# Raw Bass graph layer: earlier in-place turning of the kept adjacency panels beside the first product, and a reordered VectorE normalisation tail in the last row block

A Trainium2 kernel in raw Bass, reviewed for correctness before it was run.

## The reference

~~~python
import numpy as np
import jax
import jax.numpy as jnp
def _softmax(x, axis=-1):
    return jax.nn.softmax(x, axis=axis)
def _gelu(x):
    return jax.nn.gelu(x, approximate=True)
def _silu(x):
    return jax.nn.silu(x)
def _sigmoid(x):
    return jax.nn.sigmoid(x)
def _layernorm(x, axis=-1, eps=1e-05):
    m = jnp.mean(x, axis=axis, keepdims=True)
    v = jnp.var(x, axis=axis, keepdims=True)
    return (x - m) / jnp.sqrt(v + eps)
def _scatter_add(tgt, idx, src, axis=0):
    return tgt.at[idx].add(src)
def _segment_sum(src, seg, n):
    return jax.ops.segment_sum(src, seg, n)
kernel_name = 'mk_adj_resnorm_d1_adj_r2_19b1af'
def setup_inputs(seed: int=0):
    np.random.seed(seed)
    _w = jnp.asarray
    def _rec_inputs():
        import jax
        import jax.numpy as jnp
        _gk = jax.random.key(seed)
        x = 0.0001732 + 1 * jax.random.normal(jax.random.fold_in(_gk, 1), (5120, 64), jnp.float32)
        _a = jax.random.bernoulli(jax.random.fold_in(_gk, 2), 0.00078125, (5120, 5120))
        _a = jnp.logical_or(_a, jnp.swapaxes(_a, -1, -2))
        _a = jnp.logical_or(_a, jnp.eye(5120, dtype=bool))
        _af = _a.astype(jnp.float32)
        _af = _af * jax.random.uniform(jax.random.fold_in(_gk, 3), (5120, 5120), jnp.float32, 0.05, 0.02)
        adj = _af
        return (x, adj)
    x, adj = _rec_inputs()
    def _L0_gnn_setup():
        import jax, jax.numpy as jnp
        import numpy as np
        N_USERS = 2048
        N_ITEMS = 3072
        EMB = 64
        LN_EPS = 1e-05
        key = jax.random.key(seed)
        ks = jax.random.split(key, 10)
        N = N_USERS + N_ITEMS
        ego = jax.random.normal(ks[0], (N, EMB), jnp.float32)
        adj = (jax.random.uniform(ks[1], (N, N), jnp.float32) < 0.01).astype(jnp.float32) * 0.02
        xav = float(np.sqrt(6.0 / (EMB + EMB)))
        W_u = jax.random.uniform(ks[2], (EMB, EMB), jnp.float32, -xav, xav)
        W_i = jax.random.uniform(ks[3], (EMB, EMB), jnp.float32, -xav, xav)
        diag_u = jax.random.uniform(ks[4], (N_USERS,), jnp.float32, 0.99, 1.01)
        diag_i = jax.random.uniform(ks[5], (N_ITEMS,), jnp.float32, 0.99, 1.01)
        par_u = jax.random.uniform(ks[6], (2,), jnp.float32, 0.0, 0.99)
        par_i = jax.random.uniform(ks[7], (2,), jnp.float32, 0.0, 0.99)
        ln_gamma = jnp.ones((EMB,), jnp.float32)
        ln_beta = jnp.zeros((EMB,), jnp.float32)
        return {'ego_embeddings': ego, 'adj': adj, 'W_u': W_u, 'diag_u': diag_u, 'par_u': par_u, 'W_i': W_i, 'diag_i': diag_i, 'par_i': par_i, 'ln_gamma': ln_gamma, 'ln_beta': ln_beta}
    _L0_gnn_all = _L0_gnn_setup()
    _L0_gnn_in = {k: v for k, v in _L0_gnn_all.items() if k in ('W_u', 'diag_u', 'par_u', 'W_i', 'diag_i', 'par_i', 'ln_gamma', 'ln_beta')}
    del _L0_gnn_all
    return {'x': x, 'adj': adj, 'L0_gnn_W_u': _L0_gnn_in['W_u'], 'L0_gnn_diag_u': _L0_gnn_in['diag_u'], 'L0_gnn_par_u': _L0_gnn_in['par_u'], 'L0_gnn_W_i': _L0_gnn_in['W_i'], 'L0_gnn_diag_i': _L0_gnn_in['diag_i'], 'L0_gnn_par_i': _L0_gnn_in['par_i'], 'L0_gnn_ln_gamma': _L0_gnn_in['ln_gamma'], 'L0_gnn_ln_beta': _L0_gnn_in['ln_beta']}
def reference(x, adj, L0_gnn_W_u, L0_gnn_diag_u, L0_gnn_par_u, L0_gnn_W_i, L0_gnn_diag_i, L0_gnn_par_i, L0_gnn_ln_gamma, L0_gnn_ln_beta):
    import jax
    import jax.numpy as jnp
    def _L0_gnn_ref(ego_embeddings, adj, W_u, diag_u, par_u, W_i, diag_i, par_i, ln_gamma, ln_beta):
        import jax, jax.numpy as jnp
        import numpy as np
        N_USERS = 2048
        N_ITEMS = 3072
        EMB = 64
        LN_EPS = 1e-05
        nu = diag_u.shape[0]
        res = ego_embeddings
        ego_u = ego_embeddings[:nu]
        ego_i = ego_embeddings[nu:]
        u = par_u[0] * par_u[1] * (diag_u[:, None] * ego_u @ W_u) + ego_u
        i = par_i[0] * par_i[1] * (diag_i[:, None] * ego_i @ W_i) + ego_i
        e = jnp.concatenate([u, i], axis=0)
        h = adj @ (adj.T @ e)
        mu = jnp.mean(h, axis=-1, keepdims=True)
        var = jnp.var(h, axis=-1, keepdims=True)
        out = (h - mu) * jax.lax.rsqrt(var + LN_EPS) * ln_gamma + ln_beta + res
        return out
    x = _layernorm(x + _L0_gnn_ref(x, adj, L0_gnn_W_u, L0_gnn_diag_u, L0_gnn_par_u, L0_gnn_W_i, L0_gnn_diag_i, L0_gnn_par_i, L0_gnn_ln_gamma, L0_gnn_ln_beta), axis=-1)
    return x
_drawn_inputs = setup_inputs
def setup_inputs(seed=0):
    import zlib
    import numpy as np
    out = dict(_drawn_inputs(seed))
    spreads = {'L0_gnn_ln_gamma': (1.0, 0.2), 'L0_gnn_ln_beta': (0.0, 0.1)}
    factors = {'L0_gnn_diag_u': 8.0, 'L0_gnn_W_i': 6.067, 'L0_gnn_diag_i': 8.0}
    for name, (base, spread) in spreads.items():
        noise = np.random.default_rng([zlib.crc32(name.encode()), seed]).standard_normal(out[name].shape)
        drawn = base * np.exp(spread * noise) if base else spread * noise
        out[name] = jnp.asarray(drawn.astype(out[name].dtype))
    for name, factor in factors.items():
        out[name] = (out[name] * factor).astype(out[name].dtype)
    return out
~~~

## The kernel before

This version passed the check below.

~~~python
from contextlib import ExitStack
import concourse.bass as bass
from concourse import mybir
F32 = mybir.dt.float32
ALU = mybir.AluOpType
ACT = mybir.ActivationFunctionType
P = 128
Q = 32
SLABS = 4
EPS = 1e-05
def gnn_layer(nc, x, adj, weights, diags, vectors, constants, n_users, out):
    N, D = x.shape
    NT = N // P
    NU = n_users // P
    KEPT = 8
    RINGED = NT - KEPT
    SLAB = N // SLABS
    BANKS = N // 2 // 512
    PIECE = N // BANKS
    GROUPS = SLAB // P
    PG = 2
    PIECES = GROUPS // PG
    ROWS = 256
    R = ROWS // Q
    NBLOCKS = N // ROWS
    TPB = ROWS // P
    NB = RINGED // TPB
    S = 3
    TW = 4 * ROWS
    BESIDE = ([(0, n) for n in range(7)], [(0, n) for n in range(7, 10)] + [(1, n) for n in range(4)],
              [(1, n) for n in range(4, 10)])
    ROUNDS = KEPT // 2
    TURNS = {3: range(0, 3), 4: range(3, 7), 5: range(7, 11), 6: range(11, 15), 7: range(15, 20)}
    EARLY = 2
    PP = 5
    AFTER = {0: (), 2: (0, 2), 3: (0, 2, 4), 4: (0, 1, 2, 4), 5: (0, 1, 2, 3, 4)}
    assert D == 64 and NB == 3 * ROUNDS + 4 and KEPT + (KEPT - EARLY) * PP == NT - 2
    with ExitStack() as ctx:
        def sb(name, shape):
            return ctx.enter_context(nc.sbuf_tensor(name, shape, F32))
        def sem(name):
            return ctx.enter_context(nc.semaphore(name))
        t_at = S * PG * P * R
        y_at = t_at + S * TW
        y_width = 2 * BANKS * 4 * D
        ring = sb("ring", [P, y_at + y_width])
        y_sb = ring[:, y_at:y_at + y_width]
        assert BANKS * PIECE <= t_at and t_at + BANKS * PIECE <= y_at + y_width
        yt_sb = [ring[:, t_at + k * 512:t_at + (k + 1) * 512] for k in range(BANKS)]
        kept = sb("kept", [P, KEPT * N])
        x_all = sb("x_all", [P, NT * D])
        const_sb = sb("const_sb", [P, P + D])
        ident = const_sb[:, 0:P]
        fold_sb = const_sb[:, P:P + D]
        vec_sb = sb("vec_sb", [P, 2 * D + 4])
        gamma_sb = vec_sb[:, 0:D]
        beta_sb = vec_sb[:, D:2 * D]
        par = vec_sb[:, 2 * D:2 * D + 4]
        small = sb("small", [P, (TPB + 1) * P + 2 * 512])
        ks_sb = small[:, 0:512]
        diag_sb = small[0:NBLOCKS, 0:ROWS]
        xd = small[:, 512:512 + P]
        xt = small[:, 512 + P:512 + 2 * P]
        e_sb = [small[:, 512 + 2 * P + s * D:512 + 2 * P + (s + 1) * D] for s in range(2)]
        ht_sb = small[:, 0:(TPB + 1) * P]
        kt_sb = [small[:, (TPB + 1) * P + s * 512:(TPB + 1) * P + (s + 1) * 512] for s in range(2)]
        wz = sb("wz", [P, 3 * D])
        w_sb = wz[:, 0:D]
        du = wz[:, D:D + NT]
        di = wz[:, D + NT:D + 2 * NT]
        cf = wz[:, D + 2 * NT:D + 3 * NT]
        assert D + 3 * NT <= 3 * D
        z_sb = [wz[:, r * D:(r + 1) * D] for r in range(3)]
        stat = sb("stat", [P, 43])
        par_prod = stat[:, 0:2]
        eps = stat[:, 39:40]
        ss = stat[:, 0:3]
        sd = stat[:, 3:6]
        rstd = stat[:, 6:9]
        bn = [stat[:, 9 + 6 * r:15 + 6 * r] for r in range(3)]
        mv = stat[:, 27:33]
        sd2 = stat[:, 33:36]
        rstd2 = stat[:, 36:39]
        shift = stat[:, 40:43]
        bank = [ctx.enter_context(nc.psum_tensor(f"bank{b}", [P, 512], F32)) for b in range(8)]
        xt_ps, e_ps = bank[5], bank[6]
        h_ps = [bank[0], bank[1], bank[2]]
        hk_ps = [bank[3], bank[4]]
        kt_ps = bank[7]
        hp_ps = bank[5]
        junk_ps = bank[6]
        yt_back = [bank[5], bank[6], bank[7], bank[0], bank[1]]
        vec_in = sem("vec_in")
        w_in = sem("w_in")
        diag_in = sem("diag_in")
        x_in = sem("x_in")
        x_rest_in = sem("x_rest_in")
        piece_in = [[sem(f"piece_in{s}_{k}") for k in range(BANKS)] for s in range(2)]
        kept_in = [sem(f"kept_in{s}") for s in range(KEPT)]
        zeroed = sem("zeroed")
        diag_t = sem("diag_t")
        factors = sem("factors")
        xd_ready = sem("xd_ready")
        xt_turned = sem("xt_turned")
        xt_ready = sem("xt_ready")
        xw_ready = sem("xw_ready")
        e_ready = sem("e_ready")
        x2_ready = sem("x2_ready")
        bank_done = sem("bank_done")
        yt_out_v = sem("yt_out_v")
        yt_out_a = sem("yt_out_a")
        y_turned = sem("y_turned")
        y_out_v = sem("y_out_v")
        y_out_a = sem("y_out_a")
        raw_in = [sem(f"raw_in{s}") for s in range(S)]
        t_ready = sem("t_ready")
        t_used = sem("t_used")
        ks_ready = sem("ks_ready")
        kt_turned = sem("kt_turned")
        kt_back = sem("kt_back")
        kt_ready = sem("kt_ready")
        kt_used = sem("kt_used")
        ht_ready = sem("ht_ready")
        hp_ready = sem("hp_ready")
        ss_ready = sem("ss_ready")
        sd_ready = sem("sd_ready")
        rstd_ready = sem("rstd_ready")
        z_scaled = sem("z_scaled")
        z_times_gamma = sem("z_times_gamma")
        z_ready = sem("z_ready")
        bn_ready = sem("bn_ready")
        mv_ready = sem("mv_ready")
        sd2_ready = sem("sd2_ready")
        rstd2_ready = sem("rstd2_ready")
        shift_ready = sem("shift_ready")
        out_ready = sem("out_ready")
        stored = sem("stored")
        block = ctx.enter_context(nc.Block())
        adj_panels = adj.rearrange("(b p s) c -> b s p c", p=P, s=TPB)
        x_blocks = x.rearrange("(b p s) d -> p b (s d)", p=P, s=TPB)
        out_blocks = out.rearrange("(b p s) d -> p b (s d)", p=P, s=TPB)
        x_by_block = x_all[:, :].rearrange("p (b c) -> p b c", b=NBLOCKS)
        adj_slabs = adj.rearrange("(b i r) (g c) -> b g i r c", i=Q, r=R, g=SLABS)
        def moving(piece, half):
            return piece.rearrange("p g (m h c) -> p h g m c", m=2, h=2)[:, half]
        def of_bank(panel, k):
            return panel.rearrange("p (g k c) -> p k g c", g=SLABS, k=BANKS)[:, k]
        def of_slabs(ap):
            return ap.rearrange("p (g a j) -> p g a j", g=SLABS, j=Q)
        def by_slab(ap):
            return ap.rearrange("p (a g j) -> p g a j", g=SLABS, j=Q)
        def slot(s, k):
            at = s * t_at + k * PIECE
            return ring[:, at:at + PIECE].rearrange("p (g c) -> p g c", g=SLABS)
        def kept_slot(s):
            return kept[:, s * N:(s + 1) * N]
        def y_of(group, u, half):
            at = ((2 * group + u) * 2 + half) * D
            return y_sb[:, at:at + D]
        def t_slot(n):
            return ring[:, t_at + (n % S) * TW:t_at + (n % S + 1) * TW]
        def x_tile(t):
            return x_all[:, bass.ds(t * D, D)]
        def raw_slot(piece):
            at = piece % S * PG * P * R
            return ring[:, at:at + PG * P * R]
        def groups_beside(p):
            if isinstance(p, int) and p < KEPT:
                return list(TURNS.get(p, []))
            if isinstance(p, int) and p >= NT - 2:
                return []
            first = EARLY * GROUPS - 2 * KEPT
            return [2 * p + first, 2 * p + (first + 1)]
        def rounds(eng, visit):
            def three(i):
                for u in range(3):
                    done = None if u == 1 or (u == 0 and is_at(i, 0)) else 2 * i + (0 if u == 2 else -1)
                    visit(i, u, [(2 * i + o, o, n) for o, n in BESIDE[u]], done)
            three(0)
            with eng.Fori(1, ROUNDS) as i:
                three(i)
            for b in range(3 * ROUNDS, NB):
                visit(b // 3, b % 3, [], KEPT - 1 if b == 3 * ROUNDS else None)
        def job_tiles(done):
            return TPB if done is None else TPB + 1
        def tile_of(b, r, done):
            return TPB * b + r if r < TPB else NT - KEPT + done
        def is_at(b, value):
            return isinstance(b, int) and b == value
        @block.sync
        def _(sp):
            def load_kept(s):
                t = NT - KEPT + s
                sp.dma_start(kept_slot(s), adj_panels[t // TPB, t % TPB]).then_inc(kept_in[s], 16)
            load_kept(0)
            sp.dma_start(x_by_block[:, NB:], x_blocks[:, NB:]).then_inc(x_in, 16)
            sp.dma_start(vec_sb[:, :], vectors.to_broadcast([P, 2 * D + 4])).then_inc(vec_in, 16)
            sp.dma_start(w_sb, weights).then_inc(w_in, 16)
            load_kept(1)
            load_kept(2)
            sp.dma_start(x_by_block[:, :NB], x_blocks[:, :NB]).then_inc(x_rest_in, 16)
            for s in range(3, KEPT):
                load_kept(s)
            for s in range(2):
                for k in range(BANKS):
                    sp.dma_start(slot(s, k), of_bank(adj_panels[0, s], k)).then_inc(piece_in[s][k], 16)
            with sp.Fori(1, RINGED // 2) as i:
                for s in range(2):
                    panel = adj_panels[bass.ds(i, 1), s].rearrange("b p c -> (b p) c")
                    for k in range(BANKS):
                        sp.wait_ge(bank_done, 2 * BANKS * i + (BANKS * (KEPT + s - 2) + k + 1))
                        sp.dma_start(slot(s, k), of_bank(panel, k)).then_inc(piece_in[s][k], 16)
            def load(i, u, beside, done):
                b = 3 * i + u
                for q in range(PIECES):
                    if is_at(b, 0) and q < S:
                        sp.wait_ge(bank_done, BANKS * (NT - 2) + min(PG * (q + 1), BANKS))
                    else:
                        sp.wait_ge(t_ready, b * GROUPS + PG * (q + 1 - S))
                    dst = raw_slot(PIECES * u + q)
                    for g in range(SLABS):
                        src = adj_slabs[bass.ds(b, 1), g, :, :, P * PG * q:P * PG * (q + 1)]
                        sp.dma_start(dst[Q * g:Q * (g + 1)].rearrange("i (r c) -> i r c", r=R),
                                     src.rearrange("b i r c -> (b i) r c")).then_inc(raw_in[(PIECES * u + q) % S], 16)
            rounds(sp, load)
        @block.gpsimd
        def _(pool):
            nc.gpsimd.memset(wz[:, D:D + 2 * NT], 0.0).then_inc(zeroed, 1)
            def norm_sum(b, done):
                tiles = job_tiles(done)
                pool.wait_ge(z_scaled, b + 1)
                z = wz[:, 0:tiles * D]
                nc.gpsimd.tensor_tensor(z.rearrange("p (t d) -> p t d", d=D), z.rearrange("p (t d) -> p t d", d=D),
                                        gamma_sb.rearrange("p (t d) -> p t d", t=1).to_broadcast([P, tiles, D]),
                                        ALU.mult).then_inc(z_times_gamma, 1)
                pool.wait_ge(z_times_gamma, b + 1)
                for r in range(tiles):
                    last = nc.gpsimd.tensor_tensor(z_sb[r], z_sb[r], x_tile(tile_of(b, r, done)), ALU.add)
                last.then_inc(z_ready, 1)
            def add(i, u, beside, done):
                b = 3 * i + u
                if not is_at(b, 0):
                    norm_sum(b - 1, done)
            rounds(pool, add)
            norm_sum(NB - 1, None)
        @block.scalar
        def _(act):
            act.dma_start(diag_sb, diags).then_inc(diag_in, 16)
            act.dma_start(const_sb[:, :], constants).then_inc(diag_in, 16)
            def turn_out(p):
                act.wait_ge(xt_turned, p + 1)
                if not is_at(p, 0):
                    act.wait_ge(xw_ready, p)
                nc.scalar.copy(xt, xt_ps[:, 0:P]).then_inc(xt_ready, 1)
            def kept_stage(k, n):
                if not (is_at(k, 0) and n == 0):
                    act.wait_ge(kt_turned, k * GROUPS + n)
                panel = kept[:, bass.ds(k * N, N)].rearrange("p (g n a j) -> p n g a j", g=SLABS, n=GROUPS, j=Q)
                nc.scalar.copy(by_slab(ks_sb), panel[:, n]).then_inc(ks_ready, 1)
            def kept_out(k, n):
                if not is_at(k, KEPT - 1):
                    kept_stage(k + (n + 1) // GROUPS, (n + 1) % GROUPS)
                elif n + 1 < GROUPS:
                    kept_stage(k, n + 1)
                else:
                    act.wait_ge(kt_turned, KEPT * GROUPS)
                panel = kept[:, bass.ds(k * N, N)].rearrange("p (a n c) -> p n a c", a=4, n=GROUPS)
                nc.scalar.copy(panel[:, n], kt_ps[:, :].rearrange("p (a c) -> p a c", a=4)).then_inc(kt_back, 1)
            turn_out(0)
            with act.Fori(1, min(TURNS) + 1) as p:
                turn_out(p)
            act.wait_ge(bank_done, BANKS * (EARLY + 1))
            kept_stage(0, 0)
            for p, turns in TURNS.items():
                for group in turns:
                    kept_out(group // GROUPS, group % GROUPS)
                    if group == turns[0]:
                        turn_out(p + 1)
            def turn_kept(k):
                for u in range(PP):
                    kept_out(k, 2 * u)
                    turn_out(PP * k + (KEPT - PP * EARLY + u + 1))
                    kept_out(k, 2 * u + 1)
            act.wait_ge(bank_done, BANKS * KEPT)
            with act.Fori(EARLY, KEPT - 1) as k:
                turn_kept(k)
            turn_kept(KEPT - 1)
            turn_out(NT - 1)
            for k in range(3, BANKS):
                act.wait_ge(bank_done, BANKS * (NT - 1) + k + 1)
                nc.scalar.copy(by_slab(yt_sb[k]), of_slabs(bank[k][:, :])).then_inc(yt_out_a, 1)
            for k in (1, 3):
                act.wait_ge(y_turned, k + 1)
                nc.scalar.copy(y_sb[:, k * 512:(k + 1) * 512], yt_back[k][:, :]).then_inc(y_out_a, 1)
            def kept_copy(k, n):
                if not (is_at(k, 0) and n < 2):
                    act.wait_ge(kt_used, k * GROUPS + n - 1)
                panel = kept[:, bass.ds(k * N, N)].rearrange("p (a n c) -> p n a c", a=4, n=GROUPS)
                nc.scalar.copy(kt_sb[n % 2].rearrange("p (a c) -> p a c", a=4), panel[:, n]).then_inc(kt_ready, 1)
            def norm_copy(b, u, done):
                act.wait_ge(t_used, (b + 1) * GROUPS)
                if done is not None:
                    act.wait_ge(kt_used, (done + 1) * GROUPS)
                if not is_at(b, 0):
                    act.wait_ge(hp_ready, b)
                if done is not None:
                    nc.scalar.copy(ht_sb[:, ROWS:ROWS + P], hk_ps[0 if u == 1 else 1][:, 0:P])
                nc.scalar.copy(ht_sb[:, 0:ROWS].rearrange("p (i r) -> p r i", r=R),
                               h_ps[u][:, 0:ROWS].rearrange("p (r i) -> p r i", r=R)).then_inc(ht_ready, 1)
            def norm_first(b, tiles):
                act.wait_ge(hp_ready, b + 1)
                if not is_at(b, 0):
                    act.wait_ge(rstd_ready, b)
                for r in range(tiles):
                    last = nc.scalar.activation(junk_ps[:, r * D:(r + 1) * D], hp_ps[:, r * D:(r + 1) * D],
                                                ACT.Square, accum_out=ss[:, r:r + 1])
                last.then_inc(ss_ready, 1)
                act.wait_ge(ss_ready, b + 1)
                nc.scalar.activation(sd[:, 0:tiles], ss[:, 0:tiles], ACT.Sqrt, bias=eps,
                                     scale=1.0 / D).then_inc(sd_ready, 1)
            def norm_scale(b, tiles):
                act.wait_ge(rstd_ready, b + 1)
                if not is_at(b, 0):
                    act.wait_ge(out_ready, b)
                for r in range(tiles):
                    last = nc.scalar.activation(z_sb[r], hp_ps[:, r * D:(r + 1) * D], ACT.Copy,
                                                scale=rstd[:, r:r + 1])
                last.then_inc(z_scaled, 1)
            def norm_second(b, tiles):
                act.wait_ge(mv_ready, b + 1)
                if not is_at(b, 0):
                    act.wait_ge(rstd2_ready, b)
                nc.scalar.activation(sd2[:, 0:tiles], mv[:, 1:2 * tiles:2], ACT.Sqrt,
                                     bias=eps).then_inc(sd2_ready, 1)
            def norm_last(b, done):
                act.wait_ge(shift_ready, b + 1)
                for r in range(job_tiles(done)):
                    last = nc.scalar.activation(x_tile(tile_of(b, r, done)), z_sb[r], ACT.Identity,
                                                bias=shift[:, r:r + 1], scale=rstd2[:, r:r + 1])
                last.then_inc(out_ready, 1)
            def store(b):
                act.wait_ge(out_ready, b + 1)
                act.dma_start(out_blocks[:, bass.ds(b, 1)], x_by_block[:, bass.ds(b, 1)]).then_inc(stored, 16)
                if is_at(b, 3 * ROUNDS - 1):
                    act.dma_start(out_blocks[:, NB:], x_by_block[:, NB:]).then_inc(stored, 16)
            def evacuate(i, u, beside, done):
                b = 3 * i + u
                steps = {}
                if not is_at(b, 0):
                    tiles = job_tiles(done)
                    steps = {0: lambda: norm_copy(b - 1, (u - 1) % 3, done),
                             1: lambda: norm_first(b - 1, tiles),
                             3: lambda: norm_scale(b - 1, tiles),
                             5: lambda: norm_second(b - 1, tiles),
                             6: lambda: (norm_last(b - 1, done), store(b - 1))}
                for j in range(7):
                    for k, _odd, n in beside[j:j + 1]:
                        kept_copy(k, n)
                    if j in steps:
                        steps[j]()
            act.wait_ge(kt_back, KEPT * GROUPS)
            rounds(act, evacuate)
            norm_copy(NB - 1, (NB - 1) % 3, None)
            norm_first(NB - 1, TPB)
            norm_scale(NB - 1, TPB)
            norm_second(NB - 1, TPB)
            norm_last(NB - 1, None)
            store(NB - 1)
            act.wait_ge(stored, 16 * (NB + 1))
        @block.vector
        def _(dve):
            nc.vector.memset(eps, EPS).then_inc(factors, 1)
            dve.wait_ge(vec_in, 16)
            dve.wait_ge(zeroed, 1)
            nc.vector.tensor_tensor(par_prod, par[:, 0:4:2], par[:, 1:4:2], ALU.mult).then_inc(factors, 1)
            dve.wait_ge(factors, 2)
            nc.vector.tensor_copy(cf[:, 0:NU], par_prod[:, 0:1].to_broadcast([P, NU]))
            nc.vector.tensor_copy(cf[:, NU:NT], par_prod[:, 1:2].to_broadcast([P, NT - NU]))
            dve.wait_ge(diag_t, 1)
            diag_ps = xt_ps[:, 0:NT].rearrange("p (s b) -> p b s", s=TPB)
            nc.vector.tensor_copy(du[:, 0:NU].rearrange("p (b s) -> p b s", s=TPB), diag_ps[:, 0:NU // TPB])
            nc.vector.tensor_copy(di[:, NU:NT].rearrange("p (b s) -> p b s", s=TPB),
                                  diag_ps[:, NU // TPB:]).then_inc(factors, 1)
            dve.wait_ge(factors, 3)
            dve.wait_ge(x_in, 16)
            def embed(p, t, s):
                if not is_at(p, 0):
                    dve.wait_ge(xt_turned, p)
                nc.vector.tensor_scalar(xd[:, 0:D], x_tile(t), du[:, bass.ds(t, 1)], None, ALU.mult)
                nc.vector.tensor_scalar(xd[:, D:2 * D], x_tile(t), di[:, bass.ds(t, 1)], None,
                                        ALU.mult).then_inc(xd_ready, 1)
                dve.wait_ge(xw_ready, p + 1)
                if not (isinstance(p, int) and p < 2):
                    dve.wait_ge(bank_done, BANKS * p - BANKS)
                nc.vector.scalar_tensor_tensor(out=e_sb[s], in0=e_ps[:, 0:D], scalar=cf[:, bass.ds(t, 1)],
                                               in1=x_tile(t), op0=ALU.mult, op1=ALU.add).then_inc(e_ready, 1)
                dve.wait_ge(e_ready, p + 1)
                nc.vector.scalar_tensor_tensor(out=x_tile(t), in0=x_tile(t), scalar=2.0, in1=beta_sb,
                                               op0=ALU.mult, op1=ALU.add).then_inc(x2_ready, 1)
            for p in range(KEPT):
                embed(p, NT - KEPT + p, p % 2)
            dve.wait_ge(x_rest_in, 16)
            with dve.Fori(0, RINGED // 2) as i:
                for s in range(2):
                    embed(2 * i + (KEPT + s), 2 * i + s, s)
            for k in range(3):
                dve.wait_ge(bank_done, BANKS * (NT - 1) + k + 1)
                nc.vector.tensor_copy(by_slab(yt_sb[k]), of_slabs(bank[k][:, :])).then_inc(yt_out_v, 1)
            dve.wait_ge(bank_done, BANKS * NT)
            for k in (0, 2, 4):
                dve.wait_ge(y_turned, k + 1)
                nc.vector.tensor_copy(y_sb[:, k * 512:(k + 1) * 512], yt_back[k][:, :]).then_inc(y_out_v, 1)
            def norm_first(b, tiles):
                dve.wait_ge(sd_ready, b + 1)
                nc.vector.reciprocal(rstd[:, 0:tiles], sd[:, 0:tiles]).then_inc(rstd_ready, 1)
            def norm_stats(b, tiles):
                dve.wait_ge(z_ready, b + 1)
                for r in range(tiles):
                    last = nc.vector.bn_stats(bn[r], z_sb[r])
                last.then_inc(bn_ready, 1)
            def norm_mean(tiles):
                for r in range(tiles):
                    last = nc.vector.bn_aggr(mv[:, 2 * r:2 * r + 2], bn[r])
                last.then_inc(mv_ready, 1)
            def norm_second(b, tiles):
                dve.wait_ge(sd2_ready, b + 1)
                nc.vector.reciprocal(rstd2[:, 0:tiles], sd2[:, 0:tiles]).then_inc(rstd2_ready, 1)
                dve.wait_ge(rstd2_ready, b + 1)
                nc.vector.scalar_tensor_tensor(out=shift[:, 0:tiles], in0=mv[:, 0:2 * tiles:2], scalar=-1.0,
                                               in1=rstd2[:, 0:tiles], op0=ALU.mult, op1=ALU.mult
                                               ).then_inc(shift_ready, 1)
            def turn(i, u, beside, done):
                b = 3 * i + u
                first, stats, mean, second = (5, 7, 8, 9) if beside else (4, 6, 7, 8)
                tiles = job_tiles(done)
                for n in range(GROUPS):
                    piece = PIECES * u + n // PG
                    if n % PG == 0:
                        turns = PIECES * i + (piece // S + 1)
                        dve.wait_ge(raw_in[piece % S], 16 * SLABS * turns)
                    if not (is_at(b, 0) and n < S):
                        dve.wait_ge(t_used, b * GROUPS + n - S + 1)
                    if not is_at(b, 0) and n == mean:
                        dve.wait_ge(bn_ready, b)
                    raw = raw_slot(piece).rearrange("p (r w a c) -> p w a r c", r=R, w=PG, c=Q)
                    turned = t_slot(GROUPS * u + n).rearrange("p (a r c) -> p a r c", a=4, r=R)
                    nc.vector.transpose(turned, raw[:, n % PG]).then_inc(t_ready, 1)
                    if not is_at(b, 0):
                        if n == first:
                            norm_first(b - 1, tiles)
                        if n == stats:
                            norm_stats(b - 1, tiles)
                        if n == mean:
                            norm_mean(tiles)
                        if n == second:
                            norm_second(b - 1, tiles)
            dve.wait_ge(y_turned, BANKS)
            rounds(dve, turn)
            norm_first(NB - 1, TPB)
            norm_stats(NB - 1, TPB)
            dve.wait_ge(bn_ready, NB)
            norm_mean(TPB)
            norm_second(NB - 1, TPB)
        @block.tensor
        def _(pe):
            pe.wait_ge(diag_in, 32)
            for s in range(TPB):
                tr = pe.transpose(xt_ps[:, s * NBLOCKS:(s + 1) * NBLOCKS], diag_sb[:, s:ROWS:TPB],
                                  ident[0:NBLOCKS, 0:NBLOCKS])
            tr.then_inc(diag_t, 1)
            def turn_x(p):
                pe.wait_ge(xd_ready, p + 1)
                if not is_at(p, 0):
                    pe.wait_ge(xt_ready, p)
                pe.transpose(xt_ps[:, 0:P], xd, ident).then_inc(xt_turned, 1)
            def embed(p):
                pe.wait_ge(xt_ready, p + 1)
                if not is_at(p, 0):
                    pe.wait_ge(e_ready, p)
                pe.matmul(e_ps[:, 0:D], xt, w_sb, start=True, stop=True).then_inc(xw_ready, 1)
            def kept_turn(group):
                pe.wait_ge(ks_ready, group + 1)
                if not is_at(group, 0):
                    pe.wait_ge(kt_back, group)
                for a in range(4):
                    tr = pe.transpose(kt_ps[:, a * P:(a + 1) * P], ks_sb[:, a * P:(a + 1) * P], ident)
                tr.then_inc(kt_turned, 1)
            def multiply(p, pieces, s, landed=None, last=False):
                pe.wait_ge(e_ready, p + 1)
                turns = groups_beside(p)
                for k in range(BANKS):
                    if landed is not None:
                        pe.wait_ge(piece_in[s][k], landed)
                    for half in range(2):
                        mm = pe.matmul(bank[k][D * half:D * (half + 1), :], e_sb[s], moving(pieces[k], half),
                                       start=is_at(p, 0), stop=last)
                    mm.then_inc(bank_done, 1)
                    if k == 1 and not last:
                        turn_x(p + 1)
                    if k == 3 and not last:
                        embed(p + 1)
                    if k in AFTER[len(turns)]:
                        kept_turn(turns[AFTER[len(turns)].index(k)])
            turn_x(0)
            pe.wait_ge(w_in, 16)
            embed(0)
            for p in range(KEPT):
                pe.wait_ge(kept_in[p], 16)
                multiply(p, [of_bank(kept_slot(p), k) for k in range(BANKS)], p % 2)
            def two_panels(i):
                for s in range(2):
                    multiply(2 * i + (KEPT + s), [slot(s, k) for k in range(BANKS)], s, 16 * (i + 1),
                             last=is_at(i, RINGED // 2 - 1) and s == 1)
            with pe.Fori(0, RINGED // 2 - 1) as i:
                two_panels(i)
            two_panels(RINGED // 2 - 1)
            for k in range(BANKS):
                if k < 3:
                    pe.wait_ge(yt_out_v, k + 1)
                else:
                    pe.wait_ge(yt_out_a, k - 2)
                if k == 2:
                    pe.wait_ge(kt_back, KEPT * GROUPS)
                for a in range(4):
                    tr = pe.transpose(yt_back[k][:, a * P:(a + 1) * P], yt_sb[k][:, a * P:(a + 1) * P], ident)
                tr.then_inc(y_turned, 1)
            def group(b, u, n):
                pe.wait_ge(t_ready, b * GROUPS + n + 1)
                for v in range(2):
                    for half in range(2):
                        at = (2 * half + v) * ROWS
                        mm = pe.matmul(h_ps[u][D * half:D * (half + 1), 0:ROWS], y_of(n, v, half),
                                       t_slot(GROUPS * u + n)[:, at:at + ROWS], start=(n == 0 and v == 0),
                                       stop=(n == GROUPS - 1 and v == 1))
                mm.then_inc(t_used, 1)
            def kept_group(b, k, odd, n):
                pe.wait_ge(kt_ready, k * GROUPS + n + 1)
                if n == 0 and not (isinstance(b, int) and b < 3):
                    pe.wait_ge(ht_ready, b - 1)
                for v in range(2):
                    for half in range(2):
                        at = (2 * half + v) * P
                        mm = pe.matmul(hk_ps[odd][D * half:D * (half + 1), 0:P], y_of(n, v, half),
                                       kt_sb[n % 2][:, at:at + P], start=(n == 0 and v == 0),
                                       stop=(n == GROUPS - 1 and v == 1))
                mm.then_inc(kt_used, 1)
            def norm_fold(b, done):
                pe.wait_ge(ht_ready, b + 1)
                if not is_at(b, 0):
                    pe.wait_ge(z_scaled, b)
                tiles = [slice(r, ROWS, TPB) for r in range(TPB)]
                if done is not None:
                    tiles.append(slice(ROWS, ROWS + P))
                for r, rows in enumerate(tiles):
                    mm = pe.matmul(hp_ps[:, r * D:(r + 1) * D], ht_sb[:, rows], fold_sb, start=True, stop=True)
                mm.then_inc(hp_ready, 1)
            def product(i, u, beside, done):
                b = 3 * i + u
                if not (isinstance(b, int) and b < 3):
                    pe.wait_ge(ht_ready, b - 2)
                behind = {0: (), 6: (1, 3, 4, 6, 7, 9), 7: (1, 2, 4, 5, 7, 8, 9)}[len(beside)]
                for n in range(GROUPS):
                    group(b, u, n)
                    if n == 1 and not is_at(b, 0):
                        norm_fold(b - 1, done)
                    if n in behind:
                        kept_group(b, *beside[behind.index(n)])
            pe.wait_ge(y_out_v, 3)
            pe.wait_ge(y_out_a, 2)
            rounds(pe, product)
            norm_fold(NB - 1, None)
_INS = ['x', 'adj', 'L0_gnn_W_u', 'L0_gnn_diag_u', 'L0_gnn_par_u', 'L0_gnn_W_i', 'L0_gnn_diag_i',
        'L0_gnn_par_i', 'L0_gnn_ln_gamma', 'L0_gnn_ln_beta']
def kernel(**inputs):
    import numpy as _np
    import concourse.bacc as _bacc
    from concourse import mybir as _mybir
    from concourse.bass_utils import run_bass_kernel_spmd as _run
    nc = _bacc.Bacc("TRN2", target_bir_lowering=False, num_devices=1, dynamic_dma_scratch_size=64)
    d = {name.removeprefix('L0_gnn_'): _np.asarray(inputs[name]) for name in _INS}
    features = d['x'].shape[1]
    given = {
        'x': d['x'], 'adj': d['adj'],
        'weights': _np.concatenate([d['W_u'], d['W_i']]),
        'diags': _np.concatenate([d['diag_u'], d['diag_i']]).reshape(-1, 256),
        'vectors': _np.concatenate([d['ln_gamma'], d['ln_beta'], d['par_u'], d['par_i']])[None],
        'constants': _np.concatenate([_np.eye(128, dtype=_np.float32),
                                      _np.tile(_np.eye(features, dtype=_np.float32) - _np.float32(1.0 / features),
                                               (2, 1))], axis=1),
    }
    arrays, args = {}, []
    for name, a in given.items():
        a = _np.ascontiguousarray(a)
        arrays[f"in_{name}_dram"] = a
        args.append(nc.dram_tensor(f"in_{name}_dram", a.shape, _mybir.dt.from_np(a.dtype), kind="ExternalInput").ap())
    args.append(d['diag_u'].shape[0])
    args.append(nc.dram_tensor("out_0_dram", d['x'].shape, _mybir.dt.float32, kind="ExternalOutput").ap())
    gnn_layer(nc, *args)
    r = _run(nc, [arrays], core_ids=[0])
    return r.results[0]["out_0_dram"]
~~~

## The change

The change spreads the first twenty transposed groups of the kept panels over panels 1 to 7, two or three per panel, instead of packing three to five into panels 3 to 7. ScalarE stages the first group as soon as kept panel 0 has landed, then writes turned groups back once the first product has finished with the panel they come from. In the last row block VectorE issues all its transposes first and finishes the previous block's statistics afterwards, so waits on those statistics no longer delay the transposes. The shared tail of the normalisation becomes the helper `norm_rest`.

~~~diff
--- before.py
+++ after.py
@@ -29,12 +29,12 @@
     TW = 4 * ROWS
     BESIDE = ([(0, n) for n in range(7)], [(0, n) for n in range(7, 10)] + [(1, n) for n in range(4)],
               [(1, n) for n in range(4, 10)])
     ROUNDS = KEPT // 2
-    TURNS = {3: range(0, 3), 4: range(3, 7), 5: range(7, 11), 6: range(11, 15), 7: range(15, 20)}
+    TURNS = {1: range(0, 2), **{p: range(3 * p - 4, 3 * p - 1) for p in range(2, KEPT)}}
     EARLY = 2
     PP = 5
-    AFTER = {0: (), 2: (0, 2), 3: (0, 2, 4), 4: (0, 1, 2, 4), 5: (0, 1, 2, 3, 4)}
+    AFTER = {0: (), 2: (0, 2), 3: (0, 2, 4)}
     assert D == 64 and NB == 3 * ROUNDS + 4 and KEPT + (KEPT - EARLY) * PP == NT - 2
     with ExitStack() as ctx:
         def sb(name, shape):
             return ctx.enter_context(nc.sbuf_tensor(name, shape, F32))
@@ -265,14 +265,14 @@
                 else:
                     act.wait_ge(kt_turned, KEPT * GROUPS)
                 panel = kept[:, bass.ds(k * N, N)].rearrange("p (a n c) -> p n a c", a=4, n=GROUPS)
                 nc.scalar.copy(panel[:, n], kt_ps[:, :].rearrange("p (a c) -> p a c", a=4)).then_inc(kt_back, 1)
-            turn_out(0)
-            with act.Fori(1, min(TURNS) + 1) as p:
+            for p in range(min(TURNS) + 1):
                 turn_out(p)
-            act.wait_ge(bank_done, BANKS * (EARLY + 1))
+            act.wait_ge(kept_in[0], 16)
             kept_stage(0, 0)
             for p, turns in TURNS.items():
+                act.wait_ge(bank_done, BANKS * p)
                 for group in turns:
                     kept_out(group // GROUPS, group % GROUPS)
                     if group == turns[0]:
                         turn_out(p + 1)
@@ -428,11 +428,18 @@
                 dve.wait_ge(rstd2_ready, b + 1)
                 nc.vector.scalar_tensor_tensor(out=shift[:, 0:tiles], in0=mv[:, 0:2 * tiles:2], scalar=-1.0,
                                                in1=rstd2[:, 0:tiles], op0=ALU.mult, op1=ALU.mult
                                                ).then_inc(shift_ready, 1)
+            def norm_rest(b, tiles):
+                norm_stats(b, tiles)
+                dve.wait_ge(bn_ready, b + 1)
+                norm_mean(tiles)
+                norm_second(b, tiles)
             def turn(i, u, beside, done):
                 b = 3 * i + u
                 first, stats, mean, second = (5, 7, 8, 9) if beside else (4, 6, 7, 8)
+                if is_at(b, NB - 1):
+                    first, stats, mean, second = 5, None, None, None
                 tiles = job_tiles(done)
                 for n in range(GROUPS):
                     piece = PIECES * u + n // PG
                     if n % PG == 0:
@@ -453,15 +460,14 @@
                         if n == mean:
                             norm_mean(tiles)
                         if n == second:
                             norm_second(b - 1, tiles)
+                if is_at(b, NB - 1):
+                    norm_rest(b - 1, tiles)
             dve.wait_ge(y_turned, BANKS)
             rounds(dve, turn)
             norm_first(NB - 1, TPB)
-            norm_stats(NB - 1, TPB)
-            dve.wait_ge(bn_ready, NB)
-            norm_mean(TPB)
-            norm_second(NB - 1, TPB)
+            norm_rest(NB - 1, TPB)
         @block.tensor
         def _(pe):
             pe.wait_ge(diag_in, 32)
             for s in range(TPB):
~~~

## The check

The check is the build for the chip, then a run in the instruction-level simulator with its race detector on. The run must end, and the outputs must be finite and agree with the reference within bounds. The ways it can end:

A. it passes
B. a data race: two accesses to the same memory (SBUF, PSUM or DRAM) that nothing orders, a PSUM bank conflict among them
C. a semaphore race: a wait that different increments can meet, or an increment or clear that is not ordered with a wait and can change what the wait sees
D. deadlock or hang: instructions wait on each other for ever, whether the build finds the cycle, the simulator stops, or the run times out
E. NaN or inf turns up in an output or on the way
F. wrong values: finite, but they differ from the reference by more than the check allows
G. a read of memory that was never written or still holds another tile's data, or an access out of bounds
H. the build refuses the kernel: no space, an operand or instruction that the hardware rules do not allow, or a check of the builder such as low-precision accumulation
I. the chip stops the program with an error

## The review, before the run

Constants: NT=40, KEPT=8, BANKS=5, GROUPS=10, PIECES=5, NB=16, EARLY=2.

**Turn schedule.** `TURNS` becomes 1:{0,1}, 2:{2..4}, 3:{5..7}, 4:{8..10}, 5:{11..13}, 6:{14..16}, 7:{17..19}. That is 20 groups, each once and in order. `groups_beside(8)` continues with 20 and 21. Lengths are 0, 2 or 3, so every lookup in the shortened `AFTER` exists.

**In-place overwrite of `kept`, the place deserving least trust.** `kept_out` writes columns that PE read as its moving operand. PE reads slot 0 only in `multiply(0)`, and groups 0 and 1 are written after `act.wait_ge(bank_done, BANKS * p)` with p=1, which is 5 and means panel 0 is finished. Slot 1 is first written for group 10 at p=4, behind bank_done>=20, while panel 1 ends at 10. Slot 2 is written only after the remaining wait for 40. Stage and write-back use the same columns, `g*1280 + n*128`, and PE has turned the staged copy before the write-back.

**Early stage read.** `kept_stage(0, 0)` now precedes any bank_done wait. `act.wait_ge(kept_in[0], 16)` covers the load, and sharing slot 0 with `multiply(0)` is read against read. Slots 1 and 2 are staged behind bank_done waits that imply PE's own `kept_in` waits.

**`ks_sb` over `diag_sb`.** Both start at column 0 of `small`, and the first stage now comes much earlier. `turn_out(0)` waits for xt_turned>=1. That needs xd_ready>=1, which VectorE gives only after diag_t and factors>=3. The diagonal load and both PE reads are therefore ordered before the write.

**ScalarE against PE.**
- ScalarE runs `turn_out(0)`, `turn_out(1)`, then `kept_stage(0,0)`. `multiply(0)` needs only xt_ready up to 2, so bank_done reaches 5.
- In `multiply(1)`, `kept_turn(0)` has ks_ready=1, and `turn_x(2)` has xt_ready=2. `kept_turn(1)` needs ks_ready 2 and kt_back 1, both from `kept_out(0,0)`. `embed(2)` needs xt_ready 3 from `turn_out(2)`, which sits between the two turns.
- With three turns (k=0,2,4), the first `kept_out` feeds the k=2 turn, `turn_out(p+1)` feeds the k=3 embed, and the second `kept_out` feeds the k=4 turn. The third waits for that turn.
- The next bank_done wait needs only work already fed. After p=7, `turn_out(8)` has run and `turn_kept(2)` starts at 9.

**PSUM.** `kt_ps` is bank 7 alone in this phase, guarded by kt_turned and kt_back. The accumulators in banks 0 to 4 are untouched.

**VectorE, b=15.** This visit is a Python int with `done=None`, so tiles=2. `first=5`, and the other three positions are None and match no n. The transpose at n=5 needs t_used>=153. PE passes `norm_fold(14)` at n=1 using ht_ready 15 and z_scaled 14, neither of which depends on the moved code. rstd_ready then reaches 15, and ScalarE and GpSimd produce z_ready 15.

After ten transposes, `norm_rest(14)` waits z_ready>=15 and bn_ready>=15, then supplies mv_ready, rstd2_ready and shift_ready. ScalarE waits there before `norm_copy(15)`, but neither the transposes nor PE's groups need that copy. `norm_fold(15)` needs z_scaled 15, already given. Block 15 runs the same helper with bn_ready>=16. Each semaphore still increments once per block.

**Scratch reuse.** `bn`, `mv`, `rstd2` and `shift` for block 14 are rewritten behind z_ready or sd2_ready, which follow ScalarE's out_ready>=14 wait and hence block 13's last reads. For block 15 the chain runs through out_ready>=15.

**Numerics and build.** Arithmetic, layouts and instruction kinds are unchanged. The short ScalarE loop is unrolled, and with the new `TURNS` it ends at `turn_out(1)`.

Chances: A 94%, B 2%, C 1%, D 1.5%, E 0.2%, F 0.5%, G 0.3%, H 0.4%, I 0.1%.

Forecast: A

## The result

The version passed the check.

## An earlier try

An earlier version of this change deadlocked:

~~~text
DeadlockException: Deadlock detected!
simulate(): machine quiescent with 36 timeline(s) still parked — deadlock:
  core 0 I-1700: parked on SemWait { wait: SyncWait { sync_type: semaphore, id: 157, ant_name: Some("mv_ready"), wait_mode: sem_ge_imm, wait_value: Some(15), wait_reg: None }, receive_overhead_ns: 4 }
  core 0 I-2356: parked on SemWait { wait: SyncWait { sync_type: semaphore, id: 156, ant_name: Some("bn_ready"), wait_mode: sem_ge_imm, wait_value: Some(15), wait_reg: None }, receive_overhead_ns: 7 }
  core 0 I-2358: parked on DeviceAcquire { device: Engine { engine: DVE, component: WAIT_STAGE }, role: OTHER, parts: DeviceParts { mask: 65535, mode: 0 } }
  core 0 I-2359: parked on DeviceAcquire { device: Engine { engine: DVE, component: WAIT_STAGE }, role: OTHER, parts: DeviceParts { mask: 65535, mode: 0 } }
  core 0 I-2360: parked on DeviceAcquire { device: Engine { engine: DVE, component: WAIT_STAGE }, role: OTHER, parts: DeviceParts { mask: 65535, mode: 0 } }
  core 0 I-2361: parked on DeviceAcquire { device: Engine { engine: DVE, component: WAIT_STAGE }, role: OTHER, parts: DeviceParts { mask: 65535, mode: 0 } }
[cut]
~~~

From that version to this one:

~~~diff
--- before.py
+++ after.py
@@ -429,11 +429,16 @@
                 nc.vector.scalar_tensor_tensor(out=shift[:, 0:tiles], in0=mv[:, 0:2 * tiles:2], scalar=-1.0,
                                                in1=rstd2[:, 0:tiles], op0=ALU.mult, op1=ALU.mult
                                                ).then_inc(shift_ready, 1)
+            def norm_rest(b, tiles):
+                norm_stats(b, tiles)
+                dve.wait_ge(bn_ready, b + 1)
+                norm_mean(tiles)
+                norm_second(b, tiles)
             def turn(i, u, beside, done):
                 b = 3 * i + u
                 first, stats, mean, second = (5, 7, 8, 9) if beside else (4, 6, 7, 8)
                 if is_at(b, NB - 1):
-                    first, stats, mean, second = 5, 9, 9, 9
+                    first, stats, mean, second = 5, None, None, None
                 tiles = job_tiles(done)
                 for n in range(GROUPS):
                     piece = PIECES * u + n // PG
@@ -456,13 +461,12 @@
                             norm_mean(tiles)
                         if n == second:
                             norm_second(b - 1, tiles)
+                if is_at(b, NB - 1):
+                    norm_rest(b - 1, tiles)
             dve.wait_ge(y_turned, BANKS)
             rounds(dve, turn)
             norm_first(NB - 1, TPB)
-            norm_stats(NB - 1, TPB)
-            dve.wait_ge(bn_ready, NB)
-            norm_mean(TPB)
-            norm_second(NB - 1, TPB)
+            norm_rest(NB - 1, TPB)
         @block.tensor
         def _(pe):
             pe.wait_ge(diag_in, 32)
~~~

## Which parts matter

Each of these was run through the same check:

- the change without its part at lines 269 to 275 (from `turn_out(0)`) of the kernel before: deadlocked ("DeadlockException: Deadlock detected! / simulate(): machine quiescent with 31 timeline(s) still parked — deadlock: /   core 0 I-1760: parked on SemWait { wait: SyncWait { sync_type: semaphore, id: 129, ant_name: Some("xw_ready"), wait_mode: sem_ge_imm, wait_value: Some(3), wait_reg: None }, receive_overhead_ns: 11 }")
- the change without its part at lines 460 to 463 (from `norm_stats(NB - 1, TPB)`) of the kernel before: passed the check

## Why

The version does not deadlock because every wait that was added or moved is met by work that does not depend on what comes after that wait. Two runs deadlocked, and each shows what one misplaced wait does.

**ScalarE feeding PE.** `TURNS` now starts at panel 1. In `multiply(1)` PE reaches `kept_turn(0)` right after k=0, when bank_done is 6. That turn waits for ks_ready>=1, which `kept_stage(0, 0)` gives. In the passing version ScalarE runs `turn_out(0)`, `turn_out(1)`, `act.wait_ge(kept_in[0], 16)`, then `kept_stage(0, 0)`. None of these needs more of PE than `turn_x(1)`, inside `multiply(0)`.

The run without this part decides the point. ScalarE then kept `act.wait_ge(bank_done, BANKS * (EARLY + 1))`, which is 15, in front of `kept_stage(0, 0)`. PE stands at `kept_turn(0)` with bank_done at 6, and ScalarE stands at 15. VectorE waits in `embed` with p=2 for xw_ready>=3, because PE's `embed(2)` comes at k=3, behind the blocked turn. The printed line, xw_ready with value 3, fits that wait. The PE and ScalarE waits are read from the code, since the printed list shows only one.

The new wait `act.wait_ge(bank_done, BANKS * p)` asks only for panels before p. A value of `BANKS * (p + 1)` would need 10 at p=1, while PE stops at k=2 with 8, waiting for ks_ready>=2 (not run).

**The write-back into `kept`.** Groups 0 to 9 go into panel 0 from p=1 on, and groups 10 to 19 into panel 1 from p=4 on, so a panel is overwritten only after its own product. The bank_done wait orders this. The code offers a second order: `kept_out(0, 0)` first stages group 1, which waits for kt_turned>=1, and PE raises that only after all of `multiply(0)`. Similarly, `turn_out(1)` waits for xt_turned>=2, which PE raises after its own wait on kept_in[0]. Whether either new ScalarE wait could be dropped alone was not run. Turning a group beside its own panel, ahead of the bank whose matmuls read that group's columns, would let the write-back overtake those matmuls (not run).

**The VectorE tail at b=15.** The earlier try set `first, stats, mean, second = 5, 9, 9, 9`. At n=9, `dve.wait_ge(bn_ready, b)` stands before the transpose and asks for 15. The fifteenth increment comes from `norm_stats(14)`, which stands after that transpose in the same trip. VectorE waited for itself. ScalarE's `norm_second(14)` waited for mv_ready>=15, which VectorE gives later still. Both values are in the printed message.

With None, that wait is not emitted, and `norm_rest` places `dve.wait_ge(bn_ready, b + 1)` after `norm_stats`. `norm_first(14)` is at n=5, as in the earlier try; the kernel before had it at n=4. Through sd_ready it needs hp_ready 15, which PE gives after group 1 of block 15, and VectorE has already turned that group. The ten transposes need nothing from the postponed statistics.

**The last four lines.** The run that kept them passed. They are `norm_rest(NB - 1, TPB)` written out, so that part is only tidying.

The evidence does not settle whether the change is faster, nor what each of the other parts does alone.

## On a chip

No run on a chip is shown. The write-back into `kept`, like every count on a last matmul, relies on PE finishing matmuls in program order, which the Trainium skill's page "TensorE: Matmul & The Clock Gate" states. Timing on the chip rests on nothing shown.

## The review in hindsight

The review forecast A, and the version passed. Two of its steps match what the runs decided.

The first is the ScalarE against PE walk. It set `kept_turn(0)` against ks_ready=1 and listed `turn_out(0)` and `turn_out(1)` as what ScalarE runs before `kept_stage(0,0)`, with `multiply(0)` needing xt_ready only up to 2. By the code, the run without that part stopped there.

The second is the VectorE paragraph. It noted that the other three positions "are None and match no n", and that `norm_rest(14)` supplies mv_ready, rstd2_ready and shift_ready after the ten transposes. The earlier try failed on the order of the bn_ready wait and `norm_stats`.

One matter of weight remains. It named the in-place overwrite of `kept` as the place deserving least trust, while both failures shown were waits placed ahead of work on which their own increments depend. The overwrite has a second ordering behind the panel's product, through kt_turned, that the review did not draw on; it said only that PE has turned the staged copy before the write-back. Its conclusions there still stand.

## What to carry to other kernels

When a schedule is moved earlier, recheck every wait that stood in front of the old start: in the run without that part, a bank_done wait for 15 stayed ahead of the copy that PE already needed at 6, and the run deadlocked. When steps of one engine are folded into the same trip, write out the order of wait, work and increment inside that trip, because an engine that waits for an increment that only its own later work makes never moves. Read the parked list for the waiter, then find in code order which engine holds the missing increment.
